# A change to a kernel

A Trainium2 kernel in Tile. Each change is traced through the code before it is run; then its result is given, and at the end why.

## The inputs

The reference program's inputs, by name, type and shape:

~~~text
L0_attn_x: float32 [16, 256, 256]
L0_attn_wq: float32 [256, 256]
L0_attn_wk: float32 [64, 256]
L0_attn_wv: float32 [64, 256]
L0_attn_wo: float32 [256, 256]
L0_ffn_Wr: float32 [8, 256]
L0_ffn_Wg: float32 [8, 256, 128]
L0_ffn_Wu: float32 [8, 256, 128]
L0_ffn_Wd: float32 [8, 128, 256]
L0_ffn_Wg_s: float32 [256, 128]
L0_ffn_Wu_s: float32 [256, 128]
L0_ffn_Wd_s: float32 [128, 256]
L1_attn_qkv_w: float32 [3072, 256]
L1_attn_g_w: float32 [2048, 256]
L1_attn_b_w: float32 [16, 256]
L1_attn_gk_w: float32 [16, 256]
L1_attn_conv_w: float32 [3072, 4]
L1_attn_out_norm_w: float32 [128]
L1_attn_o_w: float32 [256, 2048]
L1_ffn_lut: float32 [16]
L1_ffn_gate_idx: int32 [688, 256]
L1_ffn_up_idx: int32 [688, 256]
L1_ffn_down_idx: int32 [256, 688]
~~~

## The kernel

This version passes the check below. Parts that the changes do not touch are left out, as marked.

~~~python
from contextlib import ExitStack
from itertools import cycle
import numpy as np
import concourse.bass as bass
import concourse.tile as tile
from concourse import mybir
from concourse._compat import with_exitstack
F32 = mybir.dt.float32
I32 = mybir.dt.int32
U8 = mybir.dt.uint8
F16 = mybir.dt.float16
BF16 = mybir.dt.bfloat16
F32R = mybir.dt.float32r
AF = mybir.ActivationFunctionType
ALU = mybir.AluOpType
AX = mybir.AxisListType
PSUM = bass.MemoryType.PSUM
DRAM = bass.MemoryType.DRAM
P = 128
B, S, D = 16, 256, 256
NT = B * S // P
NSB = NT // 4
EPS = 1e-5
# ... lines 24 to 27 left out
G = H1 // KV1
LEVELS = (2, 4, 8, 16, 32)
XS = 2.0**12
WS, NS, OS, HS = 2.0**13, 2.0**10, 20.0, 0.5
PS0_BUFS = {"s": 3, "m": 3, "e": 1, "y": 1}
PS0_ROLE = {"s": "s", "t": "s", "p": "m", "n": "e", "v": "m", "o": "m", "r": "s", "e": "e", "y": "y", "l": "m", "g": "m"}
PS_BUFS = {"pr": 2, "fr": 3, "bk": 3}
INTER1, NLUT = 688, 16
LOOKED_UP = (("gidx", INTER1, D), ("uidx", INTER1, D), ("didx", D, INTER1))
FC = [(i * P, min(P, INTER1 - i * P)) for i in range((INTER1 + P - 1) // P)]
def bcast(ap, axis, n):
    shape = list(ap.shape)
    shape.insert(axis, n)
    return ap.unsqueeze(axis).to_broadcast(shape)
def weave(*parts):
    turns = sorted((lo + (hi - lo) * (k + 0.5) / n, at, g) for at, (g, n, lo, hi) in enumerate((*x, 0, 1)[:4] if len(x) == 2 else x for x in parts) if g is not None for k in range(n))
    for _, _, g in turns:
        next(g, None)
@with_exitstack
def kernel_body(ctx: ExitStack, tc: tile.TileContext, a, out):
    nc = tc.nc
    PE, ACT, DVE, POOL = nc.tensor, nc.scalar, nc.vector, nc.gpsimd
    persist = ctx.enter_context(tc.tile_pool(name="persist", bufs=1))
    dram = ctx.enter_context(tc.tile_pool(name="scratch", bufs=1, space=DRAM))
    psum = None
    ident = persist.tile([P, P], F32, tag="ident", name="ident")
    nc.sync.dma_start(out=ident, in_=a["ident"])
    x = persist.tile([P, NT, D], F32, tag="x", name="x")
    def load_x(tiles):
        nc.sync.dma_start(
            out=x[:, tiles.start : tiles.stop, :],
            in_=a["x"][P * tiles.start : P * tiles.stop, :].rearrange("(n p) d -> p n d", p=P),
        )
    load_x(slice(0, 2))
    neghalf = persist.tile([P, 16], F32, tag="neghalf", name="neghalf")
    POOL.memset(neghalf, -0.5)
    def rsqrt_(t, n):
        POOL.tensor_tensor(t, t, neghalf[:, :n], ALU.pow)
    identh = persist.tile([P, P], F16, tag="identh", name="identh")
    DVE.tensor_copy(identh, ident)
    def normed(pool, name, tiles, xn, scale):
        n = len(tiles)
        st = pool.tile([P, 4, 6], F32, tag="ln_st", name=f"st_{name}", bufs=2)
        mv = pool.tile([P, 4, 2], F32, tag="ln_mv", name=f"mv_{name}", bufs=2)
        rs = pool.tile([P, 4], F32, tag="ln_rs", name=f"rs_{name}", bufs=2)[:, :n]
        for i, t in enumerate(tiles):
            DVE.bn_stats(st[:, i, :], x[:, t, :])
            DVE.bn_aggr(mv[:, i, :], st[:, i, :])
        DVE.tensor_scalar(rs, mv[:, :n, 1], EPS, None, ALU.add)
        rsqrt_(rs, n)
        if scale != 1:
            DVE.tensor_scalar(rs, rs, scale, None, ALU.mult)
        for i, t in enumerate(tiles):
            DVE.tensor_scalar(xn[i], x[:, t, :], mv[:, i, 0:1], rs[:, i : i + 1], ALU.subtract, ALU.mult)
    def halve(pair, src):
        ACT.copy(pair[0], src)
        DVE.tensor_tensor(pair[1], src, pair[0].bitcast(F32) if pair[0].dtype == F32R else pair[0], ALU.subtract)
    def three(ps, l, r):
        todo = [(c, m, n) for c in range(2) for m, n in ((0, 0), (0, 1), (1, 0))]
        for k, (c, m, n) in enumerate(todo):
            PE.matmul(ps, lhsT=l[m][:, c], rhs=r[n][:, c], start=k == 0, stop=k == len(todo) - 1)
    def normed_pair(pool, tiles, tag, bufs, bank, dt=F32R, scale=1):
        n, nm = len(tiles), f"{tag}_{tiles[0]}"
        xn = pool.tile([P, n, D], F32, tag="ln_xn", name=f"xn_{nm}", bufs=1)
        normed(pool, nm, tiles, [xn[:, i] for i in range(n)], scale)
        pair = [pool.tile([P, 2, n * P], dt, tag=f"{tag}{m}", name=f"{tag}{m}_{nm}", bufs=bufs) for m in range(2)]
        cs = 4 // n
        for c0 in range(0, 2, cs):
            pt = bank(f"xnp_{nm}_{c0}").rearrange("p (c t) -> p c t", c=cs)
            for c in range(cs):
                for i in range(n):
                    PE.transpose(pt[:, c, i * P : (i + 1) * P], xn[:, i, (c0 + c) * P : (c0 + c + 1) * P], ident)
            halve([t[:, c0 : c0 + cs] for t in pair], pt)
        return pair
    ones = persist.tile([P, P], F32, tag="ones", name="ones")
    POOL.memset(ones, 1.0)
    def greatest_of(p, bank, ts, name, sizes=()):
        n = len(ts)
        m = p.tile([P, n], F32, tag="mx", name=f"mx_{name}", bufs=2)
        for k, parts in enumerate(ts):
            mk = p.tile([P, len(parts)], F32, tag=f"mk{k}", name=f"mk_{name}_{k}", bufs=2)
            for l, t in enumerate(parts):
                t = t("max")
                DVE.tensor_reduce(mk[:, l : l + 1], t, AX.XY if len(t.shape) == 3 else AX.X, ALU.max, apply_absolute_value=True)
                yield
            DVE.tensor_reduce(m[:, k : k + 1], mk, AX.X, ALU.max)
        for k, size in sizes:
            DVE.tensor_tensor(m[:, k : k + 1], m[:, k : k + 1], size, ALU.mult)
        pm = bank(f"pm_{name}")
        PE.transpose(pm[:n, :P], m, ident)
        mt = p.tile([n, 1], F32, tag="mt", name=f"mt_{name}", bufs=2)
        DVE.tensor_reduce(mt, pm[:n, :P], AX.X, ALU.max)
        diag = p.tile([n, n], F32, tag="diag", name=f"diag_{name}", bufs=2)
        DVE.tensor_scalar(diag, ident[:n, :n], mt[:, 0:1], None, ALU.mult)
        pb = bank(f"pb_{name}")
        PE.matmul(pb[:, :n], lhsT=ones[:n, :], rhs=diag, start=True, stop=True)
        out = p.tile([P, n], F32, tag="most", name=f"most_{name}", bufs=2)
        DVE.tensor_scalar(out, pb[:, :n], 1e-12, None, ALU.max)
        return out
    def scales(p, most, name, bufs=2):
        n = most.shape[-1]
        up, down = (p.tile([P, n], F32, tag=f"{k}_{name[:2]}", name=f"{k}_{name}", bufs=bufs) for k in ("up", "down"))
        DVE.reciprocal(up, most)
        DVE.tensor_scalar(up, up, WS, None, ALU.mult)
        DVE.tensor_scalar(down, most, 1.0 / (WS * NS), None, ALU.mult)
        return up, down
    def split(pair, t, scale):
        ACT.activation(pair[0], t, AF.Copy, scale=scale)
        DVE.scalar_tensor_tensor(pair[1], t, scale, pair[0], ALU.mult, ALU.subtract)
    def now(g):
        while True:
            try:
                next(g)
            except StopIteration as e:
                return e.value
    wl = {k: dram.tile([cols, rows], F32, tag=f"wl_{k}", name=f"wl_{k}") for k, rows, cols in LOOKED_UP}
    def lookups(pool, bank):
        R, L = P // NLUT, 688
        def small(n, shape, dt=F32):
            return pool.tile([P] + shape, dt, tag=f"lk_{n}", name=f"lk_{n}", bufs=1)
        lut, value, entry, rest = small("lut", [1]), small("value", [1]), small("entry", [R]), small("rest", [R])
        nc.sync.dma_start(out=lut, in_=bcast(a["lut"], 1, R).unsqueeze(2))
        nc.sync.dma_start(out=value, in_=a["value"])
        nc.sync.dma_start(out=entry, in_=a["rows8"])
        parts = small("parts", [R, 3], BF16)
        DVE.tensor_scalar(entry, entry, lut[:, 0:1], None, ALU.mult)
        DVE.tensor_copy(parts[:, :, 0], entry)
        DVE.tensor_tensor(rest, entry, parts[:, :, 0], ALU.subtract)
        DVE.tensor_copy(parts[:, :, 1], rest)
        DVE.tensor_tensor(parts[:, :, 2], rest, parts[:, :, 1], ALU.subtract)
        yield
        flat = {}
        for name in wl:
            flat[name] = dram.tile([P, 2 * L], BF16, tag=f"ix_{name}", name=f"ix_{name}")
            src = a[name].rearrange("(p m) -> p m", p=P)
            for at in range(0, 2 * L, L):
                ix = pool.tile([P, L], I32, tag="lk_w", name=f"ix_{name}_{at}", bufs=1)
                xb = pool.tile([P, L], BF16, tag="lk_o", name=f"xb_{name}_{at}")
                nc.sync.dma_start(out=ix, in_=src[:, at : at + L])
                POOL.tensor_copy(xb, ix)
                nc.sync.dma_start(out=flat[name][:, at : at + L], in_=xb)
                yield
        for name, rows, cols in LOOKED_UP:
            n = rows // R
            for c in range(0, cols, P):
                m = min(P, cols - c)
                src = flat[name].rearrange("p m -> (p m)")[c * rows : (c + m) * rows].rearrange("(r m) -> r m", r=R)
                w = pool.tile([P, L], F32, tag="lk_w", name=f"lk_w_{name}_{c}", bufs=1)[:m, :rows].rearrange("p (r n) -> p r n", r=R)
                step = L // m
                for k0 in range(0, n, step):
                    ks = min(step, n - k0)
                    xb = pool.tile([P, L], BF16, tag="lk_x", name=f"xr_{name}_{c}_{k0}")[:, : ks * m]
                    nc.sync.dma_start(out=xb, in_=bcast(src[:, k0 * m : (k0 + ks) * m], 0, NLUT))
                    hot = pool.tile([P, L], BF16, tag="lk_o", name=f"hot_{name}_{c}_{k0}")[:, : ks * m]
                    DVE.tensor_scalar(hot, xb, value[:, 0:1], None, ALU.is_equal)
                    ps = bank(f"lk_{name}_{c}_{k0}")[:m, : ks * R * 3].rearrange("p (k r n) -> p r k n", k=ks, n=3)
                    for k in range(ks):
                        PE.matmul(ps[:, :, k, :], lhsT=hot[:, k * m : (k + 1) * m], rhs=parts, start=True, stop=True)
                    DVE.tensor_reduce(w[:, :, k0 : k0 + ks], ps, AX.X, ALU.add)
                    yield
                nc.sync.dma_start(out=wl[name][c : c + m, :], in_=w.rearrange("p r n -> p (r n)"))
    conv = persist.tile([P, 24, 4], F32, tag="conv", name="conv")
    onw, onw_size, most_conv = (persist.tile([P, 1], F32, tag=n, name=n) for n in ("onw", "onw_size", "most_conv"))
    beta = persist.tile([P, NT, H1], F32, tag="beta", name="beta")
    xd = [[dram.tile([P, 2, 512], F16, tag=f"xd{s}_{n}", name=f"xd{s}_{n}") for n in range(2)] for s in range(NSB)]
    al_d, dc_d = (dram.tile([NT, H1, P], F32, tag=n, name=n) for n in ("al_d", "dc_d"))
    ws = {}
    halves = lambda k, cols=slice(None): [a[k][c * P : (c + 1) * P, cols] for c in range(2)]
    def weights(j, p, one, stage):
        home = persist if j % 2 == 0 else p
        tile = lambda name, shape, dt=F32: home.tile([P] + shape, dt, tag=name, name=f"{name}_{j}", bufs=1)
        sources = lambda name, srcs: [lambda use, n=n, src=src: stage(f"{name}_{use}_{n}", src) for n, src in enumerate(srcs)]
        wqkv = [tile(f"wqkv{n}", [2, (G + 2) * P], F16) for n in range(2)]
        blocks = [(slice(G * j * P, G * (j + 1) * P), slice(0, G * P))]
        blocks += [(slice(at * P, (at + 1) * P), slice(to * P, (to + 1) * P)) for at, to in ((H1 + j, G), (H1 + KV1 + j, G + 1))]
        parts = sources(f"q{j}", [t for cols, _ in blocks for t in halves("qkvT", cols)])
        most = yield from greatest_of(p, one, [parts], f"q_{j}")
        up, down = scales(home, most, f"q_{j}", 1)
        for n, part in enumerate(parts):
            split([w[:, n % 2, blocks[n // 2][1]] for w in wqkv], part("split"), up[:, 0:1])
            yield
        cv = tile("cv", [G + 2, 4])
        for n, (at, to, m) in enumerate(((G * j, 0, G), (H1 + j, G, 1), (H1 + KV1 + j, G + 1, 1))):
            DVE.tensor_scalar(cv[:, to : to + m, :], conv[:, at : at + m, :], down[:, 0:1], None, ALU.mult)
        sv = tile("sv", [2])
        DVE.tensor_tensor(sv[:, 0:1], most[:, 0:1], most_conv, ALU.mult)
        DVE.tensor_scalar(sv[:, 0:1], sv[:, 0:1], 1e-12, 1e12, ALU.max, ALU.min)
        DVE.reciprocal(sv[:, 0:1], sv[:, 0:1])
        DVE.tensor_tensor(sv[:, 1:2], sv[:, 0:1], sv[:, 0:1], ALU.mult)
        DVE.tensor_scalar(sv[:, 1:2], sv[:, 1:2], DK * EPS, None, ALU.mult)
        ws[j] = dict(wqkv=wqkv, cv=cv, sv=sv)
        wg = [tile(f"wga{n}", [2, G * P], F16) for n in range(2)]
        wo = [tile(f"woa{n}", [G, D], F16) for n in range(2)]
        parts = sources(f"g{j}", halves("gT", slice(G * j * P, G * (j + 1) * P)) + [a["oT"][(G * j + h) * P : (G * j + h + 1) * P, :] for h in range(G)])
        most = yield from greatest_of(p, one, [parts[:2], parts[2:]], f"g_{j}", [(1, onw_size)])
        up, down = scales(home, most, f"g_{j}", 1)
        out = tile("outs", [3])
        DVE.tensor_tensor(out[:, 2:3], up[:, 1:2], onw, ALU.mult)
        for n, part in enumerate(parts):
            if n < 2:
                split([w[:, n] for w in wg], part("split"), up[:, 0:1])
            else:
                split([w[:, n - 2] for w in wo], part("split"), out[:, 2:3])
            yield
        DVE.tensor_scalar(out[:, 0:1], up[:, 0:1], OS / WS, None, ALU.mult)
        DVE.scalar_tensor_tensor(out[:, 1:2], down[:, 1:2], NS / OS, most[:, 0:1], ALU.mult, ALU.mult)
        ws[j].update(wg=wg, wo=wo, gdown=down, out=out)
    def gates(p, one):
        nc.sync.dma_start(out=conv, in_=a["conv"].rearrange("(n p) k -> p n k", p=P))
        nc.sync.dma_start(out=onw, in_=a["onw"].unsqueeze(1))
        DVE.scalar_tensor_tensor(onw_size, onw, -1.0, onw, ALU.mult, ALU.max)
        st = p.tile([P, 2, 2 * H1], F32, tag="ga", name="st_bgk", bufs=1)
        nc.sync.dma_start(out=st, in_=a["bgkT"].rearrange("(c p) n -> p c n", p=P))
        most = yield from greatest_of(p, one, [[lambda use: st], [lambda use: conv]], "bg")
        up, down = scales(p, most, "bg", 1)
        DVE.tensor_copy(most_conv, most[:, 1:2])
        bgk = [p.tile([P, 2, 2 * H1], F16, tag=f"bgk{n}", name=f"bgk{n}", bufs=1) for n in range(2)]
        split(bgk, st, up[:, 0:1])
        def of(b):
            xT = normed_pair(p, range(2 * b, 2 * b + 2), "xT3", 1, one, F16, NS)
            for d, t in zip(xd[b // 2], xT):
                nc.sync.dma_start(out=d[:, :, b % 2 * S : b % 2 * S + S], in_=t)
# ... lines 250 to 253 left out
            parts = p.tile([P, 4, 2, 2 * H1], F32, tag="ga", name=f"ga_{b}", bufs=1)
            z, e, l, g = (parts[:, n] for n in range(4))
            g, bt = g[:, :, :H1], beta[:, 2 * b : 2 * b + 2, :]
            DVE.tensor_scalar(z, pz, down[:, 0:1], None, ALU.mult)
            DVE.scalar_tensor_tensor(e, z, -1.0, z, ALU.mult, ALU.min)
            ACT.activation(e, e, AF.Exp)
            DVE.tensor_scalar(l, e, 1.0, None, ALU.add)
            DVE.tensor_scalar(bt, z[:, :, :H1], 0.0, None, ALU.is_ge)
            DVE.tensor_tensor(bt, bt, e[:, :, :H1], ALU.max)
            DVE.reciprocal(l[:, :, :H1], l[:, :, :H1])
            DVE.tensor_tensor(bt, bt, l[:, :, :H1], ALU.mult)
            ACT.activation(l[:, :, H1:], l[:, :, H1:], AF.Ln)
            DVE.scalar_tensor_tensor(g, z[:, :, H1:], 0.0, l[:, :, H1:], ALU.min, ALU.subtract)
            gd = p.tile([P, 2 * H1], F32, tag="gd", name=f"gd_{b}", bufs=1)
            ACT.activation(gd.rearrange("p (i h) -> p i h", i=2), g, AF.Exp, scale=1.0 / 16.0)
            yield
            pa = one(f"gc_{b}")
            PE.transpose(pa[: 2 * H1, :P], gd, ident)
            al, dc = p.tile([2 * H1, 2 * P], F32, tag="al", name=f"al_{b}", bufs=1).rearrange("p (n t) -> n p t", n=2)
# ... lines 273 to 279 left out
    def layer0(l0):
        wpool = l0.enter_context(tc.tile_pool(name="w0", bufs=1))
        p = l0.enter_context(tc.tile_pool(name="a", bufs=2))
        def bank(name, tag, dt=F32):
            return psum.tile([P, 512 if dt == F32 else 1024], dt, tag=PS0_ROLE[tag], name=name, bufs=PS0_BUFS[PS0_ROLE[tag]])
        def load(name, shape, src, queue=nc.scalar):
            t = wpool.tile(list(shape), F32, tag=name, name=f"w_{name}")
            queue.dma_start(out=t, in_=src)
            return t
        def load_pair(name, shape, srcs):
            pair = [wpool.tile([P] + list(shape), F32R, tag=f"{name}{m}", name=f"w_{name}{m}") for m in range(2)]
            for n, (at, src) in enumerate(srcs):
                hi, lo = (at(t) for t in pair)
                st = p.tile([P, 512], F32, tag="e32", name=f"st_{name}_{n}", bufs=3)
                st = st[:, : hi.shape[1] * hi.shape[2]].rearrange("p (c n) -> p c n", c=hi.shape[1])
                nc.sync.dma_start(out=st, in_=src)
                halve((hi, lo), st)
            return pair
        cpn = lambda src: src.rearrange("(c p) n -> p c n", p=P)
        whole = lambda t: t
# ... lines 300 to 302 left out
        for n in ("cmask", "cmaskT"):
            st = p.tile([P, P], F32, tag="t1", name=f"st_{n}", bufs=1)
            nc.sync.dma_start(out=st, in_=a[n])
            mb.append(wpool.tile([P, P], BF16, tag=n, name=f"w_{n}"))
            DVE.tensor_copy(mb[-1], st)
        identb = wpool.tile([P, P], BF16, tag="identb", name="identb")
        DVE.tensor_copy(identb, ident)
        Qt, Kt, V, qd, kd = [], [], [], [], []
        zero, one_ = (p.tile([P, S], BF16, tag=n, name=n, bufs=1) for n in ("zero", "one"))
        POOL.memset(zero, 0.0)
        POOL.memset(one_, 1.0)
        for n in range(3):
            Qt.append(wpool.tile([P, 4, 4, 2, P], BF16, tag=f"Qt{n}", name=f"Qt{n}"))
            Kt.append(wpool.tile([P, 2, 4, S], BF16, tag=f"Kt{n}", name=f"Kt{n}"))
# ... lines 317 to 321 left out
            qd.append(dram.tile([51, 2, 16 * S], BF16, tag=f"qd{n}", name=f"qd{n}"))
            kd.append(dram.tile([6, 8, 2, 2, 4 * S], BF16, tag=f"kd{n}", name=f"kd{n}"))
            nc.sync.dma_start(out=qd[n][48:].rearrange("n f (h t) -> (n f h) t", t=S), in_=zero[:96])
        for n in range(4):
            V.append(wpool.tile([P, 2, KV0, 25], BF16, tag=f"V{n}", name=f"V{n}"))
            POOL.memset(V[n][:, :, :, 0:1], 1.0)
        def prepare(b):
# ... lines 329 to 332 left out
            t1 = p.tile([P, 3, S], F32, tag="t1", name=f"t1_{b}", bufs=1)
            both = p.tile([P, 9 * S // 2], F32, tag="both", name=f"both_{b}", bufs=1)
            t2 = both[:, : 3 * S].rearrange("p (n t) -> p n t", n=3)
            def two(k, n0):
                ps = bank(f"{k}_{b}", "p").rearrange("p (n t) -> p n t", n=2)
                for n in range(2):
                    three(ps[:, n], [t[:, :, (n0 + n) * P : (n0 + n + 1) * P] for t in wqkv], xT)
                return ps
# ... lines 341 to 346 left out
            kv = p.tile([P, S], F32, tag="kv", name=f"kv_{b}", bufs=1)
# ... lines 348 to 372 left out
            vf = p.tile([P, 2, KV0, 8], F32, tag="vf", name=f"vf_{b}", bufs=1)
# ... lines 374 to 380 left out
        def greatest(b):
# ... lines 382 to 388 left out
            nm = p.tile([P, 2, 32], F32, tag="nm", name=f"nm_{b}")
# ... lines 390 to 405 left out
            np_ = p.tile([P, 2, 3, 32], BF16, tag="np", name=f"np_{b}", bufs=1)
            rest = p.tile([P, 2, 32], F32, tag="nr", name=f"nr_{b}", bufs=1)
# ... lines 408 to 414 left out
            nt = p.tile([96, S], BF16, tag="nt", name=f"nt_{b}", bufs=1)
            DVE.tensor_copy(nt, pt[:96, :S])
            nd = dram.tile([96, S], BF16, tag="nd", name=f"nd_{b}", bufs=2)
# ... lines 418 to 422 left out
        def attention(b):
            qt, kt, v = Qt[b % 3], Kt[b % 3], V[b % 4]
            on = p.tile([P, 2, D], F32, tag="on", name=f"on_{b}", bufs=1)
            def weights(g):
                g2, half = g // 2, g % 2
                eh, el = [], []
                for n, (k, i) in enumerate(((0, 0), (0, 1), (1, 1))):
# ... lines 430 to 433 left out
                    e32 = p.tile([P, 4, P], F32, tag="e32", name=f"e32_{b}_{g}_{n}", bufs=3)
                    ACT.activation(e32, ps, AF.Exp, scale=SC0)
                    for name, es in (("eh", eh), ("el", el)):
                        es.append(p.tile([P, 4, P], F16, tag=name, name=f"{name}_{b}_{g}_{n}", bufs=5))
# ... lines 438 to 441 left out
            def values(g, eh, el):
# ... lines 443 to 448 left out
                sums = p.tile([P, 2, 4, 8], F32, tag="sums", name=f"sums_{b}_{g}", bufs=1)
                rinv = p.tile([P, 2, 4], F32, tag="rinv", name=f"rinv_{b}_{g}", bufs=1)
# ... lines 451 to 462 left out
            oT = [p.tile([P, 2, S], F32R, tag=f"oT{m}", name=f"oT{m}_{b}", bufs=1) for m in range(2)]
# ... lines 464 to 475 left out
        def route(b, xT):
            pr = bank(f"pr_{b}", "r")
            three(pr[:NE, :S], wr, xT)
            lT = p.tile([P, S], F32, tag="h", name=f"lT_{b}")[:NE]
# ... lines 480 to 484 left out
            def small(n, w=NE):
                return p.tile([P, 2, w], F32, tag=f"rt_{n}", name=f"rt_{n}_{b}", bufs=1)
# ... lines 487 to 509 left out
            DVE.tensor_tensor(hot[1], hot[1], w2.to_broadcast([P, 2, NE]), ALU.mult)
            DVE.tensor_tensor(cs, cs, hot[1], ALU.add)
            pc = bank(f"pc_{b}", "r")
            for i in range(2):
                PE.transpose(pc[:NE, i * P : (i + 1) * P], cs[:, i, :], ident)
            cT = p.tile([P, S], F32, tag="h", name=f"cT_{b}")[:NE]
            ACT.copy(cT, pc[:NE, :S])
            cd = dram.tile([NE, S], F32, tag="cd", name=f"cd_{b}", bufs=2)
# ... lines 518 to 520 left out
        def ready(b):
            xT = normed_pair(p, range(2 * b, 2 * b + 2), "xT2", 2, lambda n: bank(n, "r"), F16, NS)
            yield
            routed[b] = xT, (yield from route(b, xT))
            yield
        def experts(b):
# ... lines 527 to 530 left out
            def up(e):
                if e < NE:
                    cb = p.tile([P, S], F32, tag="cb", name=f"cb_{b}_{e}", bufs=2)
                    nc.sync.dma_start(out=cb, in_=bcast(comb[e], 0, P))
                pgu = bank(f"pgu_{b}_{e}", "s" if last else "e").rearrange("p (n t) -> p n t", n=2)
                for n, w in enumerate((wg, wu)):
                    three(pgu[:, n], [t[:, e] for t in w], xT)
                h = p.tile([P, S], F32, tag="h", name=f"h_{b}_{e}")
                ACT.activation(h, pgu[:, 0], AF.Tanh, scale=half_down[:, 0:1])
                yield
                DVE.scalar_tensor_tensor(h, h, 1.0, pgu[:, 1], ALU.add, ALU.mult)
                DVE.scalar_tensor_tensor(h, pgu[:, 0], 0.5 * HS / (WS * NS) ** 2, h, ALU.mult, ALU.mult)
                if e < NE:
                    POOL.tensor_tensor(h, h, cb, ALU.mult)
                pair = [p.tile([P, S], F16, tag=f"h{m}", name=f"h{m}_{b}_{e}") for m in range(2)]
                halve(pair, h)
                yield
                return pair
            def down(e, pair):
                for i in range(2):
                    for k, (m, n) in enumerate(((0, 0), (0, 1), (1, 0))):
                        PE.matmul(
                            y[:, i], lhsT=pair[m][:, i * P : (i + 1) * P], rhs=wd[n][:, e, :],
                            start=e == order[0] and i == k == 0, stop=e == order[-1] and i == 1 and k == 2)
            h = yield from up(order[0])
            for n, e in enumerate(order):
                nxt = (yield from up(order[n + 1])) if n < NE else None
                down(e, h)
                h = nxt
                yield
            xs = x[:, 2 * b : 2 * b + 2, :]
            DVE.scalar_tensor_tensor(xs, y, y_down[:, 0:1], xs, ALU.mult, ALU.add)
            yield
        wo = load_pair("wo", [2, D], [(whole, cpn(a["woT"]))])
        iota8 = load("iota8", [P, NE], a["iota8"].unsqueeze(0).to_broadcast([P, NE]))
        def pieces(name, rearr):
            def bring(src):
                def stage(use):
                    t = p.tile([P, 512], F32, tag="e32", name=f"st_{name}_{use}_{src.offset}", bufs=3)
                    t = t[:, : src.shape[1] * src.shape[2]].rearrange("p (c n) -> p c n", c=src.shape[1])
                    nc.sync.dma_start(out=t, in_=src)
                    return t
                return stage
            return [bring(rearr(a[name][e : e + 2])) for e in range(0, NE, 2)] + [bring(rearr(a[f"{name}_s"].unsqueeze(0)))]
# ... lines 575 to 577 left out
        half_down, y_down = (wpool.tile([P, 1], F32, tag=n, name=n) for n in ("half_down", "y_down"))
        experts_down = []
        def pair_of(name, shape):
            return [wpool.tile([P] + shape, F16, tag=f"{name}{m}", name=f"w_{name}{m}") for m in range(2)]
        wg, wu, wd, wr = pair_of("wg", [NE + 1, 2, INTER0]), pair_of("wu", [NE + 1, 2, INTER0]), pair_of("wd", [NE + 1, D]), pair_of("wr", [2, NE])
        def expert_weights():
            most = yield from greatest_of(p, lambda n: bank(n, "r"), srcs + [[lambda use: wr32]], "experts")
            up_, down = scales(wpool, most, "experts", 1)
            experts_down.append(down)
            DVE.tensor_scalar(half_down, down[:, 0:1], 0.5, None, ALU.mult)
            DVE.tensor_tensor(y_down, most[:, 0:1], most[:, 1:2], ALU.mult)
            DVE.scalar_tensor_tensor(y_down, y_down, 1.0 / (HS * WS), most[:, 2:3], ALU.mult, ALU.mult)
            split(wr, wr32, up_[:, 3:4])
            for n in (NE // 2, *range(NE // 2)):
                for k, w in enumerate((wg, wu, wd)):
                    at = [t[:, 2 * n : min(2 * n + 2, NE + 1)] for t in w]
                    split(at if k == 2 else [t.rearrange("p e c n -> p (e c) n") for t in at], srcs[k][n]("split"), up_[:, k : k + 1])
                    yield
        of = []
        def ready_gates():
            of.append((yield from gates(p, lambda n: bank(n, "g"))))
        def to_gates(b):
            yield from of[0](b)
        def stage(name, src):
            t = p.tile([P, 512], F32, tag="e32", name=f"st_{name}", bufs=3)[:, : src.shape[-1]]
            nc.sync.dma_start(out=t, in_=src)
            return t
        STREAMS = ((prepare, 7, -3.4, -2.4), (greatest, 26, -1.7, -0.55), (attention, 34, 0, 0.9), (ready, 5, 1.3, 1.75), (experts, 28, 1.75, 2.65), (to_gates, 3, 2.65, 3.15))
        LOOK, LOAD, EXW, GTW = (120, 1, 16), (26, 5, 16), (31, -2.4, 1), (3, 1, 1.2)
        TAIL = {B - 2: ((1.2, 1.5), (1.5, 2.3), (2.3, 2.6)), B - 1: ((0.95, 1.1), (1.1, 1.9), (1.9, 2.2))}
        at = lambda b, k: TAIL[b][k - 3] if k > 2 and b in TAIL else STREAMS[k][2:]
        weave(*((make(b), n, *(b + t for t in at(b, k))) for b in range(B) for k, (make, n, *_) in enumerate(STREAMS)), (lookups(p, lambda n: bank(n, "l")), *LOOK), (weights(0, p, lambda n: bank(n, "g"), stage), *LOAD), (expert_weights(), *EXW), (ready_gates(), *GTW))
    def attention1(l1):
        gated_delta(tc, l1, a, x, ident, identh, ones, psum, (xd, al_d, dc_d, beta), ws, weights, rsqrt_)
    def ffn(l3):
        wpool = l3.enter_context(tc.tile_pool(name="w3", bufs=1))
        p = l3.enter_context(tc.tile_pool(name="c", bufs=2))
        NF, tags = len(FC), {"g": 2, "u": 2, "y": 2, "t": 2}
        def bank(name, tag):
            return psum.tile([P, 512], F32, tag=tag, name=name, bufs=tags[tag])
        def pairs(name, shape):
            return [wpool.tile([P] + shape, F32R, tag=f"{name}{m}", name=f"{name}{m}") for m in range(2)]
        wg1, wu1, wd1 = pairs("wg1", [2, NF * P]), pairs("wu1", [2, NF * P]), pairs("wd1", [NF, D])
        for pair, k in ((wg1, "gidx"), (wu1, "uidx")):
            for c in range(2):
                t = p.tile([P, NF * P], F32, tag="st", name=f"st_{k}_{c}")
                POOL.memset(t[:, INTER1:], 0.0)
                nc.sync.dma_start(out=t[:, :INTER1], in_=wl[k][c * P : (c + 1) * P, :])
                halve([w[:, c] for w in pair], t)
        t = p.tile([P, NF, D], F32, tag="std", name="std", bufs=1)
        POOL.memset(t[:, NF - 1, :], 0.0)
        for n, (r0, rows) in enumerate(FC):
            nc.sync.dma_start(out=t[:rows, n, :], in_=wl["didx"][r0 : r0 + rows, :])
        halve(wd1, t)
        def up(s, xT, h):
            for n in range(NF):
                pg, pu = bank(f"fg_{s}_{n}", "g"), bank(f"fu_{s}_{n}", "u")
                for ps, w in ((pg, wg1), (pu, wu1)):
                    three(ps, [t[:, :, n * P : (n + 1) * P] for t in w], xT)
                sg = p.tile([P, 512], F32, tag="sg1", name=f"sg1_{s}_{n}", bufs=3)
                ACT.activation(sg, pg, AF.Silu)
                DVE.tensor_tensor(sg, sg, pu, ALU.mult)
                ACT.copy(h[0][:, n, :], sg)
                POOL.tensor_tensor(h[1][:, n, :], sg, h[0][:, n, :].bitcast(F32), ALU.subtract)
                yield
        def down(s, h):
            y = p.tile([P, 4, D], F32, tag="y", name=f"y_{s}")
            for i2 in range(2):
                py = bank(f"fy_{s}_{i2}", "y").rearrange("p (i n) -> p i n", i=2)
                for i in range(2):
                    at = slice((2 * i2 + i) * P, (2 * i2 + i + 1) * P)
                    todo = [(n, m, o) for n in range(NF) for m, o in ((0, 0), (0, 1), (1, 0))]
                    for k, (n, m, o) in enumerate(todo):
                        PE.matmul(py[:, i, :], lhsT=h[m][:, n, at], rhs=wd1[o][:, n, :], start=k == 0, stop=k == len(todo) - 1)
                    if i == 0:
                        yield
                DVE.tensor_tensor(y[:, 2 * i2 : 2 * i2 + 2], x[:, 4 * s + 2 * i2 : 4 * s + 2 * i2 + 2, :], py, ALU.add)
                yield
            nc.sync.dma_start(out=out[512 * s : 512 * (s + 1), :].rearrange("(n p) d -> p n d", p=P), in_=y)
        ahead = lambda s: normed_pair(p, range(4 * s, 4 * s + 4), "xT4", 2, lambda n: bank(n, "t"))
        xT, last = ahead(0), None
        for s in range(NSB):
            now = xT
            h = [p.tile([P, NF, 512], F32R, tag=f"h{m}", name=f"h{m}_{s}") for m in range(2)]
            weave((up(s, now, h), NF), (last, 5))
            xT = ahead(s + 1) if s + 1 < NSB else None
            last = down(s, h)
        for _ in last:
            pass
    for phase in (layer0, attention1, ffn):
        with ExitStack() as stack:
            psum = stack.enter_context(tc.tile_pool(name=f"ps_{phase.__name__}", bufs=1, space=PSUM))
            phase(stack)
def gated_delta(tc, ctx, a, x, ident, identh, ones, psum, made, ws, weights, rsqrt_):
    nc = tc.nc
    PE, ACT, DVE, POOL = nc.tensor, nc.scalar, nc.vector, nc.gpsimd
    xd, al_d, dc_d, beta = made
    wp = ctx.enter_context(tc.tile_pool(name="w2", bufs=1))
    p = ctx.enter_context(tc.tile_pool(name="b", bufs=2))
    def bank(name, tag, dt=F32):
        return psum.tile([P, 512 if dt == F32 else 1024], dt, tag=tag, name=name, bufs=PS_BUFS[tag])
    one = lambda name: bank(name, "pr")
    def const(name, shape=(P, P), dt=F32):
        t = wp.tile(list(shape), dt, tag=name, name=f"c_{name}")
        nc.sync.dma_start(out=t, in_=a[name])
        return t
    nf = p.tile([P, 512], F32, tag="Tf", name="nf", bufs=2)[:, :P]
    nc.sync.dma_start(out=nf, in_=a["nbefore"])
    nbefore = wp.tile([P, P], F16, tag="nbefore", name="nbefore")
    DVE.tensor_copy(nbefore, nf)
    x0 = wp.tile([P, P, 2], F16, tag="x0", name="x0")
    for c in range(2):
        DVE.tensor_scalar(x0[:, :, c], ident, XS, None, ALU.mult)
    nident = wp.tile([P, P], F16, tag="nident", name="nident")
    DVE.tensor_scalar(nident, ident, -XS, None, ALU.mult)
    masks = p.tile([P, 512], F32, tag="Tf", name="masks", bufs=2)[:, :384].rearrange("p (n e) -> p n e", n=6)
    nc.sync.dma_start(out=masks, in_=a["blocks"])
    masks8 = wp.tile([P, 6, 64, 2], U8, tag="masks8", name="masks8")
    for c in range(2):
        DVE.tensor_copy(masks8[:, :, :, c], masks)
    pair1, odd = masks8[:, 0], {s: masks8[:, n + 1] for n, s in enumerate(LEVELS)}
    def three(ps, w, wcols, xs, xcols, flip=False):
        todo = [(c, m, n) for c in range(2) for m, n in ((0, 0), (0, 1), (1, 0))]
        for k, (c, m, n) in enumerate(todo):
            l, r = w[m][:, c, wcols], xs[n][:, c, xcols]
            PE.matmul(ps, lhsT=r if flip else l, rhs=l if flip else r, start=k == 0, stop=k == len(todo) - 1)
    def project(s, j, xT, w, r):
        nm = f"{s}_{j}"
        eq = p.tile([P, 4, G], F32, tag="eq", name=f"eq_{nm}", bufs=3)
        raw, tags = {}, cycle(("pr", "bk") if s == j == 0 else ("pr",))
        for n, ct in (("k", G), ("v", G + 1)) + tuple((h, h) for h in range(G)):
            ps = bank(f"pr_{nm}_{n}", next(tags))
            three(ps, w["wqkv"], slice(ct * P, (ct + 1) * P), xT, slice(0, 512))
            acc = p.tile([P, 512], F32, tag="acc", name=f"acc_{nm}_{n}", bufs=2)
            ACT.activation(acc, ps, AF.Copy, scale=w["cv"][:, ct, 3:4])
            to, frm = acc.rearrange("p (b t) -> p b t", b=2), ps.rearrange("p (b t) -> p b t", b=2)
            yield
            for d in (1, 2, 3):
                DVE.scalar_tensor_tensor(to[:, :, d:], frm[:, :, : S - d], w["cv"][:, ct, 3 - d : 4 - d], to[:, :, d:], ALU.mult, ALU.add)
                yield
            if n in ("k", "v"):
                raw[n] = dst = acc
            else:
                if n == 0:
                    q = p.tile([P, G, 512], F32, tag="q", name=f"q_{nm}")
                    r.update(q=q)
                dst = q[:, n, :]
            ACT.activation(dst, acc, AF.Silu)
            if n not in ("k", "v"):
                q2 = p.tile([P, 512], F32, tag="q2", name=f"q2_{nm}_{n}", bufs=1)
                ACT.activation(q2, dst, AF.Square)
            yield
            if n == "k":
# ... lines 731 to 733 left out
                ss = p.tile([P, 4], F32, tag="kss", name=f"kss_{nm}")
                k2 = p.tile([P, P], F32, tag="sq", name=f"k2_{nm}", bufs=1)
                for i in range(4):
                    ACT.activation(k2, pk[:, i, :], AF.Square, accum_out=ss[:, i : i + 1])
                DVE.tensor_scalar(ss, ss, 1e-6, None, ALU.add)
                rsqrt_(ss, 4)
                k = p.tile([P, 4, P], F32, tag="k", name=f"k_{nm}")
                for i in range(4):
                    ACT.activation(k[:, i, :], pk[:, i, :], AF.Copy, scale=ss[:, i : i + 1])
                r.update(k=k)
                yield
            elif n != "v":
                pq = bank(f"pq_{nm}_{n}", "pr")[:, :4]
                for i in range(4):
                    PE.matmul(pq[:, i : i + 1], lhsT=q2[:, i * P : (i + 1) * P], rhs=ones[:, 0:1], start=True, stop=True)
                DVE.tensor_scalar(eq[:, :, n], pq, 1e-6, w["sv"][:, 1:2], ALU.add, ALU.mult)
                yield
            else:
# ... lines 752 to 754 left out
                v = p.tile([P, 4, P], F32, tag="v", name=f"v_{nm}", bufs=3)
                ACT.activation(v.rearrange("p i d -> p (i d)"), pv, AF.Copy, scale=w["sv"][:, 0:1])
                vh = p.tile([P, 2, P], F16, tag="vh", name=f"vh_{nm}", bufs=3)
                DVE.tensor_copy(vh, v.rearrange("p (b c) d -> p b c d", c=2)[:, :, 0, :])
# ... lines 759 to 761 left out
                kT = p.tile([P, 512], F32, tag="kT", name=f"kT_{nm}")
# ... lines 763 to 767 left out
    def decays(s, j, b, r):
        nm, hs = f"{s}_{j}_{b}", slice(G * j, G * j + G)
        Dm = [p.tile([P, G, P], F32, tag=f"Dm{c}", name=f"Dm{c}_{nm}", bufs=4 + c) for c in range(2)]
# ... lines 771 to 773 left out
        for c in range(2):
            bI = p.tile([P, G, P], F32, tag="bI", name=f"bI_{nm}_{c}")
# ... lines 776 to 779 left out
        end = p.tile([P, G], F32, tag="end", name=f"end_{nm}", bufs=5)
# ... lines 781 to 783 left out
    def front(s, j, b, pr, r):
        nm, A = f"{s}_{j}_{b}", r["A"]
        XT = p.tile([P, G, P, 2], F16, tag="XT", name=f"XT_{nm}", bufs=4)
        POOL.tensor_copy(XT.rearrange("p h t c -> p h (t c)").bitcast(I32), bcast(x0.rearrange("p t c -> p (t c)").bitcast(I32), 1, G))
        cols = lambda c: slice((2 * b + c) * P, (2 * b + c + 1) * P)
# ... lines 789 to 791 left out
        kk = p.tile([P, 2, P], F32, tag="kk", name=f"kkm_{nm}", bufs=1)
        DVE.tensor_tensor(kk, pk, bcast(nbefore, 1, 2), ALU.mult)
        yield
        Th = [p.tile([P, G, P], F16, tag=f"Th{c}", name=f"Th{c}_{nm}", bufs=3 + c) for c in range(2)]
        Tl = [p.tile([P, G, P], F16, tag=f"Tl{c}", name=f"Tl{c}_{nm}", bufs=3 + c) for c in range(2)]
        for c in range(2):
            Tf = p.tile([P, 512], F32, tag="Tf", name=f"Tf_{nm}_{c}", bufs=2).rearrange("p (h t) -> p h t", h=G)
# ... lines 799 to 807 left out
        X = p.tile([P, G, P, 2], F16, tag="X", name=f"X_{nm}")
# ... lines 809 to 811 left out
        for s_ in LEVELS:
# ... lines 813 to 818 left out
            Y = p.tile([P, 2, G, 64], F16, tag="Y", name=f"Y_{nm}_{s_}")
# ... lines 820 to 833 left out
        dB = p.tile([P, G, P], F32, tag="dB", name=f"dB_{nm}", bufs=1)
# ... lines 835 to 837 left out
        py = bank(f"Y_{nm}_64", "fr").rearrange("p (c h n) -> p c h n", c=2, h=G)
# ... lines 839 to 841 left out
        Y = p.tile([P, 2, G, 64], F16, tag="Y", name=f"Y_{nm}_64")
        ACT.activation(Y, py, AF.Copy, scale=XS**-2)
# ... lines 844 to 846 left out
        XF = XT.rearrange("p h t c -> p (h t c)").rearrange("p (c h t) -> p c h t", c=2, h=G)
# ... lines 848 to 861 left out
    def back(s, j, b, pr, xT, w, r):
        nm = f"{s}_{j}_{b}"
        A, XF, Th, Tl, v = r["A"], r["XF"], r["Th"], r["Tl"], pr["v"]
        def ps(n):
            return bank(f"{n}_{nm}", "bk").rearrange("p (h d) -> p h d", h=G)
        def half(n, dt=F32, bufs=1):
            return p.tile([P, G, P], dt, tag=n, name=f"{n}_{nm}", bufs=bufs)
        def per_head(fn):
            for h in range(G):
                fn(h)
        def gate(h2):
            pg = bank(f"g_{nm}_{h2}", "pr").rearrange("p (h t) -> p h t", h=2)
            for h in (h2, h2 + 1):
                three(pg[:, h - h2, :], w["wg"], slice(h * P, (h + 1) * P), xT, slice(b * S, (b + 1) * S))
            ACT.activation(sg[:, h2 : h2 + 2, :], pg, AF.Silu, scale=w["gdown"][:, 0:1])
# ... lines 877 to 895 left out
        f = p.tile([P, 2, G], F32, tag="f", name=f"f_{nm}")
        sq = p.tile([P, P], F32, tag="sq", name=f"sq_{nm}", bufs=1)
        def finish(c, o):
            per_head(lambda h: ACT.activation(sq, o[:, h, :], AF.Square, accum_out=f[:, c, h : h + 1]))
            DVE.scalar_tensor_tensor(f[:, c], f[:, c], 1.0 / DK, pr["eq"][:, 2 * b + c, :], ALU.mult, ALU.add)
            rsqrt_(f[:, c], G)
            O = half(f"O{c}")
            per_head(lambda h: ACT.activation(O[:, h, :], o[:, h, :], AF.Copy, scale=f[:, c, h : h + 1]))
            yield
            return O
        def gated(c, O):
            pt = ps(f"ot{c}")
            per_head(lambda h: PE.transpose(pt[:, h, :], O[:, h, :], ident))
            tc_ = slice(c * P, (c + 1) * P)
            DVE.scalar_tensor_tensor(sg[:, :, tc_], pt, w["out"][:, 0:1], sg[:, :, tc_], ALU.mult, ALU.mult)
            pair = half("gh", F16), half("gl", F16)
            ACT.copy(pair[0], sg[:, :, tc_])
            POOL.tensor_tensor(pair[1], sg[:, :, tc_], pair[0], ALU.subtract)
            return pair
        def add(c, pair):
            py = bank(f"y_{nm}_{c}", "bk")[:, :D]
            todo = [(h, m, n) for h in range(G) for m, n in ((0, 0), (0, 1), (1, 0))]
            for k, (h, m, n) in enumerate(todo):
                PE.matmul(py, lhsT=pair[m][:, h, :], rhs=w["wo"][n][:, h, :], start=k == 0, stop=k == len(todo) - 1)
            xb = x[:, 4 * s + 2 * b + c, :]
            return DVE.scalar_tensor_tensor(xb, py, w["out"][:, 1:2], xb, ALU.mult, ALU.add)
# ... lines 922 to 927 left out
        st = ps("st")
# ... lines 929 to 937 left out
        R, Rh = half("R"), half("Rh", F16)
# ... lines 939 to 942 left out
        sg = p.tile([P, G, S], F32, tag="sg", name=f"sg_{nm}", bufs=1)
# ... lines 944 to 953 left out
        pair = gated(0, O0)
# ... lines 955 to 958 left out
        pair = gated(1, O1)
# ... lines 960 to 965 left out
    def stage(name, src):
        t = p.tile([P, 512], F32, tag="Tf", name=f"st_{name}", bufs=2)[:, : src.shape[-1]]
        nc.sync.dma_start(out=t, in_=src)
        return t
    def projected(n):
        s, j = steps[n]
        xTs[n] = [p.tile([P, 2, 512], F16, tag=f"xT3{m}", name=f"xT3{m}_{s}_{j}", bufs=3) for m in range(2)]
        for d, t in zip(xd[s], xTs[n]):
            nc.sync.dma_start(out=t, in_=d)
        prs[n] = {}
        yield from project(s, j, xTs[n], ws[j], prs[n])
    def unit(make, *more):
        def of(i):
            n, b = units[i]
            s, j = steps[n]
            yield from make(s, j, b, *[m[n] for m in more], *([ws[j]] if make is back else []), rs.setdefault(i, {}))
        return of
    PROJECT, WEIGHTS = (37, -3.03, -1.03), (26, -13, -6)
# ... lines 984 to 989 left out
def _constants():
# ... lines 991 to 993 left out
    turns = [np.repeat(ang.T, 32, axis=0), np.tile(np.repeat(ang.T, 16, axis=0), (2, 1))]
# ... lines 995 to 997 left out
    c = {
# ... lines 999 to 1004 left out
        "rows8": np.tile(np.eye(P // NLUT), (NLUT, 1)).astype(np.float32),
# ... lines 1006 to 1037 left out
def build(arrays):
    import concourse.bacc as bacc
    nc = bacc.Bacc("TRN2", target_bir_lowering=False, num_devices=1)
    aps = {
        k: nc.dram_tensor(f"in_{k}", v.shape, mybir.dt.from_np(v.dtype), kind="ExternalInput").ap() for k, v in arrays.items()
    }
    out = nc.dram_tensor("out_0", (B * S, D), F32, kind="ExternalOutput").ap()
    with tile.TileContext(nc, schedule_with_timeline_sim=True) as tc:
        kernel_body(tc, aps, out)
    return nc
def kernel(**inputs):
    from concourse.bass_utils import run_bass_kernel_spmd
    arrays = _laid_out(inputs)
    nc = build(arrays)
    r = run_bass_kernel_spmd(nc, [{f"in_{k}": v for k, v in arrays.items()}], core_ids=[0])
    return r.results[0]["out_0"].reshape(B, S, D)
~~~

## The check

Each version is built for the chip and then run in the instruction-level simulator with its race detector on. The run must end, and the outputs must be finite and agree with the reference within bounds. A version can fail by a data race, a semaphore race, a deadlock, NaN or inf, wrong values, a read of memory that it has not written, or a refusal by the build. The simulator fills memory that was never written with NaN and refuses most reads of bytes that still belong to an earlier tile. Tile gives a tile its slot at its first write; tiles of one tag take their slots in the order in which the code first writes them, while other ready work may be reordered; a deadlock over slots is found when the kernel is built. The race detector takes semaphore waits and drains, with what follows from them, as order. Queue order serves between TensorE's matmuls and transposes, except in the row-tile case below; on another engine it does not order a compute instruction's write after an earlier compute instruction's read, whatever the distance. It also counts as data races, when nothing orders them, two engines on one PSUM bank and 32-partition quadrant, reads included; two matmuls from different row tiles of one tiling mode into one bank and quadrant; and two Pool instructions in which different Q7 cores both read or both write the same 16 partitions, the cores being counted from each operand's start partition. A wait on an engine's compute instruction covers its earlier compute instructions. Most reads of SBUF or PSUM bytes last written under another tensor's name are refused, padding included.

## Change 1, to the kernel above

~~~diff
--- before.py
+++ after.py
@@ -140,7 +140,8 @@
                 next(g)
             except StopIteration as e:
                 return e.value
-    wl = {k: dram.tile([cols, rows], F32, tag=f"wl_{k}", name=f"wl_{k}") for k, rows, cols in LOOKED_UP}
+    wl = {k: dram.tile([2, cols, rows], F16, tag=f"wl_{k}", name=f"wl_{k}") for k, rows, cols in LOOKED_UP}
+    lut_up, lut_down, gated_up, lut_y = (persist.tile([P, 1], F32, tag=n, name=n) for n in ("lut_up", "lut_down", "gated_up", "lut_y"))
     def lookups(pool, bank):
         R, L = P // NLUT, 688
         def small(n, shape, dt=F32):
@@ -149,7 +150,16 @@
         nc.sync.dma_start(out=lut, in_=bcast(a["lut"], 1, R).unsqueeze(2))
         nc.sync.dma_start(out=value, in_=a["value"])
         nc.sync.dma_start(out=entry, in_=a["rows8"])
-        parts = small("parts", [R, 3], BF16)
+        parts, all_, most = small("parts", [R, 3], BF16), small("all", [NLUT]), small("most", [1])
+        nc.sync.dma_start(out=all_, in_=bcast(a["lut"], 0, P))
+        DVE.tensor_reduce(most, all_, AX.X, ALU.max, apply_absolute_value=True)
+        DVE.tensor_scalar(most, most, 1e-12, None, ALU.max)
+        DVE.reciprocal(lut_up, most)
+        DVE.tensor_scalar(gated_up, lut_up, HS / (WS * NS), None, ALU.mult)
+        DVE.tensor_scalar(lut_up, lut_up, WS, None, ALU.mult)
+        DVE.tensor_scalar(lut_down, most, 1.0 / (WS * NS), None, ALU.mult)
+        DVE.tensor_tensor(lut_y, most, most, ALU.mult)
+        DVE.scalar_tensor_tensor(lut_y, lut_y, 1.0 / (HS * WS), most, ALU.mult, ALU.mult)
         DVE.tensor_scalar(entry, entry, lut[:, 0:1], None, ALU.mult)
         DVE.tensor_copy(parts[:, :, 0], entry)
         DVE.tensor_tensor(rest, entry, parts[:, :, 0], ALU.subtract)
@@ -185,7 +195,11 @@
                         PE.matmul(ps[:, :, k, :], lhsT=hot[:, k * m : (k + 1) * m], rhs=parts, start=True, stop=True)
                     DVE.tensor_reduce(w[:, :, k0 : k0 + ks], ps, AX.X, ALU.add)
                     yield
-                nc.sync.dma_start(out=wl[name][c : c + m, :], in_=w.rearrange("p r n -> p (r n)"))
+                flat_w = w.rearrange("p r n -> p (r n)")
+                pair = [pool.tile([P, L], F16, tag=f"lk_w{n}", name=f"lk_w{n}_{name}_{c}", bufs=1)[:m, :rows] for n in range(2)]
+                split(pair, flat_w, lut_up[:m, 0:1])
+                for n, t in enumerate(pair):
+                    nc.sync.dma_start(out=wl[name][n, c : c + m, :], in_=t)
     conv = persist.tile([P, 24, 4], F32, tag="conv", name="conv")
     onw, onw_size, most_conv = (persist.tile([P, 1], F32, tag=n, name=n) for n in ("onw", "onw_size", "most_conv"))
     beta = persist.tile([P, NT, H1], F32, tag="beta", name="beta")
@@ -616,29 +630,26 @@
         def bank(name, tag):
             return psum.tile([P, 512], F32, tag=tag, name=name, bufs=tags[tag])
         def pairs(name, shape):
-            return [wpool.tile([P] + shape, F32R, tag=f"{name}{m}", name=f"{name}{m}") for m in range(2)]
+            return [wpool.tile([P] + shape, F16, tag=f"{name}{m}", name=f"{name}{m}") for m in range(2)]
         wg1, wu1, wd1 = pairs("wg1", [2, NF * P]), pairs("wu1", [2, NF * P]), pairs("wd1", [NF, D])
-        for pair, k in ((wg1, "gidx"), (wu1, "uidx")):
-            for c in range(2):
-                t = p.tile([P, NF * P], F32, tag="st", name=f"st_{k}_{c}")
-                POOL.memset(t[:, INTER1:], 0.0)
-                nc.sync.dma_start(out=t[:, :INTER1], in_=wl[k][c * P : (c + 1) * P, :])
-                halve([w[:, c] for w in pair], t)
-        t = p.tile([P, NF, D], F32, tag="std", name="std", bufs=1)
-        POOL.memset(t[:, NF - 1, :], 0.0)
-        for n, (r0, rows) in enumerate(FC):
-            nc.sync.dma_start(out=t[:rows, n, :], in_=wl["didx"][r0 : r0 + rows, :])
-        halve(wd1, t)
+        for m in range(2):
+            for w, k in ((wg1, "gidx"), (wu1, "uidx")):
+                POOL.memset(w[m][:, :, INTER1:], 0.0)
+                nc.sync.dma_start(out=w[m][:, :, :INTER1], in_=wl[k][m].rearrange("(c p) n -> p c n", p=P))
+            POOL.memset(wd1[m][:, NF - 1, :], 0.0)
+            whole = INTER1 // P * P
+            nc.sync.dma_start(out=wd1[m][:, : NF - 1, :], in_=wl["didx"][m, :whole].rearrange("(n p) d -> p n d", p=P))
+            nc.sync.dma_start(out=wd1[m][: INTER1 - whole, NF - 1, :], in_=wl["didx"][m, whole:])
         def up(s, xT, h):
             for n in range(NF):
                 pg, pu = bank(f"fg_{s}_{n}", "g"), bank(f"fu_{s}_{n}", "u")
                 for ps, w in ((pg, wg1), (pu, wu1)):
                     three(ps, [t[:, :, n * P : (n + 1) * P] for t in w], xT)
                 sg = p.tile([P, 512], F32, tag="sg1", name=f"sg1_{s}_{n}", bufs=3)
-                ACT.activation(sg, pg, AF.Silu)
-                DVE.tensor_tensor(sg, sg, pu, ALU.mult)
+                ACT.activation(sg, pg, AF.Silu, scale=lut_down[:, 0:1])
+                DVE.scalar_tensor_tensor(sg, sg, gated_up[:, 0:1], pu, ALU.mult, ALU.mult)
                 ACT.copy(h[0][:, n, :], sg)
-                POOL.tensor_tensor(h[1][:, n, :], sg, h[0][:, n, :].bitcast(F32), ALU.subtract)
+                POOL.tensor_tensor(h[1][:, n, :], sg, h[0][:, n, :], ALU.subtract)
                 yield
         def down(s, h):
             y = p.tile([P, 4, D], F32, tag="y", name=f"y_{s}")
@@ -651,14 +662,14 @@
                         PE.matmul(py[:, i, :], lhsT=h[m][:, n, at], rhs=wd1[o][:, n, :], start=k == 0, stop=k == len(todo) - 1)
                     if i == 0:
                         yield
-                DVE.tensor_tensor(y[:, 2 * i2 : 2 * i2 + 2], x[:, 4 * s + 2 * i2 : 4 * s + 2 * i2 + 2, :], py, ALU.add)
+                DVE.scalar_tensor_tensor(y[:, 2 * i2 : 2 * i2 + 2], py, lut_y[:, 0:1], x[:, 4 * s + 2 * i2 : 4 * s + 2 * i2 + 2, :], ALU.mult, ALU.add)
                 yield
             nc.sync.dma_start(out=out[512 * s : 512 * (s + 1), :].rearrange("(n p) d -> p n d", p=P), in_=y)
-        ahead = lambda s: normed_pair(p, range(4 * s, 4 * s + 4), "xT4", 2, lambda n: bank(n, "t"))
+        ahead = lambda s: normed_pair(p, range(4 * s, 4 * s + 4), "xT4", 2, lambda n: bank(n, "t"), F16, NS)
         xT, last = ahead(0), None
         for s in range(NSB):
             now = xT
-            h = [p.tile([P, NF, 512], F32R, tag=f"h{m}", name=f"h{m}_{s}") for m in range(2)]
+            h = [p.tile([P, NF, 512], F16, tag=f"h{m}", name=f"h{m}_{s}") for m in range(2)]
             weave((up(s, now, h), NF), (last, 5))
             xT = ahead(s + 1) if s + 1 < NSB else None
             last = down(s, h)
~~~

### Trace

1. The hunks in order.
 - `wl` becomes DRAM `[2, cols, rows]` F16. Four persist `[P, 1]` F32 tiles appear: `lut_up`, `lut_down`, `gated_up`, `lut_y`.
 - `lookups` gains `all_` and `most` (tags `lk_all`, `lk_most`), one DMA and eight DVE instructions.
 - At the end of each `c` trip, the single store of `w` becomes `flat_w`, an F16 pair under tags `lk_w0`/`lk_w1`, a `split`, and a loop of two stores.
 - `ffn` weights become F16 and load straight from `wl`. The staging tiles `st` and `std` are gone.
 - `up` takes `lut_down` and `gated_up`. The Pool subtraction loses its bitcast.
 - `down` takes `lut_y`. `ahead` and `h` move to F16, with NS as scale.

2. Shape of `wl`. For `gidx`, rows=688 and cols=256, so the tile is `[2, 256, 688]`; for `didx` it is `[2, 688, 256]`. The store `wl[name][n, c : c + m, :]` takes `[m, rows]`, and `t` is `[:m, :rows]`. They agree, down to m=48 at c=640. Closed by those two slices.

3. The added head of `lookups`. `bcast(a["lut"], 0, P)` gives `[128, 16]` and fills `all_` `[128, 16]`. `tensor_reduce` over X gives `[128, 1]`. `lut_up` is written by `reciprocal`, read for `gated_up`, then scaled in place by WS. Does `gated_up` read the unscaled value? Yes: its line stands before the scaling, and the dependence through the tile keeps that order. All operands are SBUF F32 starting at partition 0.

4. Scale algebra. Let M be the largest absolute LUT value.
 - PSUM of gate and up: g·NS·WS/M and u·NS·WS/M.
 - `lut_down` = M/(WS·NS), so Silu receives g.
 - `gated_up` = HS/(M·WS·NS), so h = HS·silu(g)·u/M².
 - `wd1` holds d·WS/M, so `py` is HS·WS/M³ times the result.
 - `lut_y` = M²·(1/(HS·WS))·M, which cancels it.
 
 Can h overflow F16? A normalised row has norm at most 16, and a column w/M has norm at most 16. So each of |g/M| and |u/M| is at most 256, and h is at most 0.5·65536 = 32768, below 65504. The scaled x is at most 16·1024 and the weights at most 8192. The scales hold.

5. Now the loop structure around the new store, traced by hand. The printed order is:
 - `for name, rows, cols in LOOKED_UP:`
 - `n = rows // R`, once per name
 - `for c in range(0, cols, P):`
 - `for k0 in range(0, n, step):` inside it
 - and, at the end of the same `c` trip, `for n, t in enumerate(pair):`
 
 Does the new loop disturb `n`? The list comprehension building `pair` has its own scope, so its `for n in range(2)` leaks nothing. The `for n, t in enumerate(pair)` is a plain statement in the generator function, so it rebinds the local `n`, leaving 1.

6. First name, `gidx`: R = 128 // 16 = 8, n = 86.
 - c=0: m=128, step = 688 // 128 = 5. k0 runs 0, 5, ..., 85, which is 18 trips, the last with ks=1. `w` is `[128, 8, 86]` and every column is written by `DVE.tensor_reduce(w[:, :, k0 : k0 + ks], ...)`. `split` reads all 688 elements, all written. The two stores run and `n` ends as 1.
 - c=128: nothing resets `n`, since `n = rows // R` is outside this loop. `range(0, 1, 5)` yields only k0=0, and `ks = min(5, 1 - 0)` = 1. The reduction writes `w[:, :, 0:1]`, that is 8 of the 688 elements per partition, at 0, 86, 172 and so on.

7. What does `split` read at c=128? `flat_w` is `w.rearrange("p r n -> p (r n)")` over `[:m, :rows]`, all 688 F32 elements. `w` was formed with `rearrange("p (r n) -> p r n", r=R)`, which takes only R, so its width stays 86 and does not shrink with the clobbered `n`. Hence `ACT.activation(pair[0], t, AF.Copy, scale=scale)` reads 680 elements per partition that the tile `lk_w_gidx_128` never wrote.
 Who wrote those bytes? Tag `lk_w` has bufs=1, so the slot held `lk_w_gidx_0`, whose name is different. The check refuses such a read. The values would be finite leftovers, but the run stops before they reach an output.

8. Does another line complete the tile first? The only writer of `w` is the reduction inside the `k0` loop; there is no memset. The old store did not rebind `n`, so every `c` trip of the earlier code ran its full count. Nothing else closes it.

9. Later names. `uidx` resets n to 86 at its head and fails likewise at c=128. `didx` sets n = 32, completes c=0, then has n = 1 from c=128 to c=640. The fault repeats.
 The turn count cannot starve: 1 + 6 yields before the tables, and fewer afterwards than the full 110, within the 120 turns of LOOK.

10. Space in layer0. The new tags add 2·688·2 = 2752 bytes plus small tiles in pool `a`, and four small tiles in persist, about 3 KB. The total cannot be formed exactly because `prepare` and the weight loads are partly left out. The larger printed tiles, with H1=16 and G=4 from the `conv` and bank shapes, come to roughly 200 KB of about 213 KB, so a refusal for space is not indicated. In `ffn` the space shrinks.

11. `ffn` loads. The memset of `w[m][:, :, 688:]` and the DMA to `[:, :, :688]` are disjoint and cover 768. For `wd1`, `whole` = 640: the DMA fills slots 0 to 4 from 640 rows, the memset covers slot 5, and the second DMA overwrites its first 48 partitions, with Tile tracking the write after write. Every byte has a writer.

12. `ffn` operands. `scalar_tensor_tensor` has one PSUM input (`pu`, or `py`) and one SBUF input, so the rule in the Trainium skill's "PSUM — Partial Sum Buffer" page of at most one PSUM tensor input for VectorE is kept. The Pool subtraction reads and writes only SBUF, all from partition 0. Both matmul operands are F16. Nothing is refused here.

13. Weighing. The rebinding of `n` is certain on every schedule, being fixed when the code is traced. It is met in layer0 at the second column block of `gidx`, before any output. The dependencies of the partial tile are otherwise tracked, so no race or deadlock precedes it. Wrong values would follow only if the read were allowed. The forecast is that the run ends on the ACT read of `lk_w_gidx_128`, over bytes that still belong to the earlier tile.

Verdict before the run: it reads memory that it has not written, or goes out of bounds (chance of passing: 2 in 100).

### Result

The version read memory that it had not written, or went out of bounds.

~~~text
RuntimeError: Attempt to read data for sbuf tensor lk_w_gidx_128_5141 (id: 827) accessed memory that's potentially conflicting with
  - lk_w_gidx_0_2507 (line 185, id: 414)
~~~

## Trying a fix

Steps 5 to 7 found this fault. The message's read tensor, `lk_w_gidx_128_5141` (id 827), is the partial tile of step 7, and `lk_w_gidx_0_2507` (line 185, id 414) is the earlier tile in the one slot of `lk_w`. The store loop needs a name other than `n`.

~~~diff
--- before.py
+++ after.py
@@ -199,6 +199,6 @@
                 pair = [pool.tile([P, L], F16, tag=f"lk_w{n}", name=f"lk_w{n}_{name}_{c}", bufs=1)[:m, :rows] for n in range(2)]
                 split(pair, flat_w, lut_up[:m, 0:1])
-                for n, t in enumerate(pair):
-                    nc.sync.dma_start(out=wl[name][n, c : c + m, :], in_=t)
+                for o, t in enumerate(pair):
+                    nc.sync.dma_start(out=wl[name][o, c : c + m, :], in_=t)
     conv = persist.tile([P, 24, 4], F32, tag="conv", name="conv")
     onw, onw_size, most_conv = (persist.tile([P, 1], F32, tag=n, name=n) for n in ("onw", "onw_size", "most_conv"))
~~~

With `o` as the loop name, `n` stays 86 for `gidx` and `uidx` and 32 for `didx`, so every column block is written in full before `split`. `o` is not used elsewhere in `lookups`. The turns come to 7 + 36 + 36 + 12 = 91 yields, and the 92nd turn finishes the last store, within 120. What remains is the space total in layer0, which omitted lines leave open, and the F16 range in `ffn`, which step 4 bounds. Chance of passing: 85 in 100.

The patched version passed the check.

The pass confirms that with `o` the full trips return, and the patch cures the fault; it was not run on a chip. It gives up no overlap and no part of the change. The comprehension for `pair` has its own scope and needs no mending. The forecast's "7 + 36 + 36 + 12 = 91 yields" is false: `didx` gives 5·7 + 3 = 38, so there are 117 yields, and the 118th turn finishes the last store, within 120.

## Why change 1 failed

The check's rule on bytes that still belong to an earlier tile decides the case: the one slot of `lk_w` passes from block to block, so each block has to write all that `split` reads. The kernel before the change has the same once-per-name `n`. It was protected by its single store, which rebinds nothing.

By the code a chip would be harmed too (not run): in every block of a name after its first, most of the table would be an earlier block's finite weights.

The trace in hindsight. Steps 5 to 7 decided it, and they hold. The recount of the patched version gives 18 trips per full `gidx` block, 110 table turns in all (36 + 36 + 38), and 117 with the 7 before them, within the 120 of step 9. Step 10's total of roughly 200 KB rested on left-out lines and estimate; the patched version keeps the same new tiles and builds, so that doubt is settled. Its pass also bears out, for the simulator and the check's inputs, the scale algebra of step 4 and the loads and operands of steps 11 and 12. Step 9's repeats in `uidx` and `didx` are the same fault, and the patched version has none of them.

To carry over. When a change adds a `for` statement inside an outer loop of a kernel builder, check whether its target name already holds a value, a bound or any other, that is read after the new loop, on the same trip or a later one, without being set again first. A comprehension's variable is harmless there, a statement's is not.
